# A change to a kernel

A Trainium2 kernel in Tile. Each change is traced through the code before it is run; then its result is given, and at the end why.

## The inputs

From the reference program:

~~~python
kernel_name = 'mk_xattn_ffn_d4_seqx_r8_94c0ba'
~~~

The reference program's inputs, by name, type and shape:

~~~text
x: float32 [32, 64, 128]
ctx_1024: float32 [32, 64, 128]
L0_xattn_ln1_g: float32 [128]
L0_xattn_ln1_b: float32 [128]
L0_xattn_ln2_g: float32 [128]
L0_xattn_ln2_b: float32 [128]
L0_xattn_Wq: float32 [128, 1024]
L0_xattn_Wkv: float32 [128, 2048]
L0_xattn_Wo: float32 [1024, 128]
L0_ffn_ln_gamma: float32 [128]
L0_ffn_ln_beta: float32 [128]
L0_ffn_fc1_q: int32 [128, 512]
L0_ffn_fc1_scales: float32 [1, 512]
L0_ffn_fc1_bias: float32 [512]
L0_ffn_fc2_q: int32 [512, 128]
L0_ffn_fc2_scales: float32 [4, 128]
L0_ffn_fc2_bias: float32 [128]
L1_xattn_Wq: float32 [128, 128]
L1_xattn_bq: float32 [128]
L1_xattn_Wk: float32 [128, 128]
L1_xattn_bk: float32 [128]
L1_xattn_Wv: float32 [128, 128]
L1_xattn_bv: float32 [128]
L1_xattn_Wo: float32 [128, 128]
L1_xattn_bo: float32 [128]
L1_ffn_w_r1: float32 [128, 32]
L1_ffn_b_r1: float32 [32]
L1_ffn_w_r2: float32 [32, 8]
L1_ffn_b_r2: float32 [8]
L1_ffn_w_h1: float32 [128, 32]
L1_ffn_b_h1: float32 [32]
L1_ffn_w_h2: float32 [32, 1]
L1_ffn_b_h2: float32 [1]
L1_ffn_expert_w1: float32 [8, 256, 64]
L1_ffn_expert_b1: float32 [8, 64]
L1_ffn_expert_w2: float32 [8, 64, 384]
L1_ffn_expert_b2: float32 [8, 384]
L1_ffn_w_s1: float32 [256, 64]
L1_ffn_b_s1: float32 [64]
L1_ffn_w_s2: float32 [64, 384]
L1_ffn_b_s2: float32 [384]
L1_ffn_shared_weight: float32 []
L1_ffn_w_f1: float32 [128, 256]
L1_ffn_b_f1: float32 [256]
L1_ffn_w_f2: float32 [256, 128]
L1_ffn_b_f2: float32 [128]
L1_ffn_integration_weight: float32 [128]
L1_ffn_mu: float32 [128]
L2_xattn_Wq: float32 [128, 128]
L2_xattn_bq: float32 [128]
L2_xattn_Wk: float32 [128, 128]
L2_xattn_bk: float32 [128]
L2_xattn_Wv: float32 [128, 128]
L2_xattn_bv: float32 [128]
L2_xattn_Wo: float32 [128, 128]
L2_xattn_bo: float32 [128]
L2_ffn_W_in: float32 [128, 512]
L2_ffn_b_in: float32 [512]
L2_ffn_W_out: float32 [512, 128]
L2_ffn_b_out: float32 [128]
L3_xattn_Wq: float32 [128, 128]
L3_xattn_bq: float32 [128]
L3_xattn_Wk: float32 [128, 128]
L3_xattn_bk: float32 [128]
L3_xattn_Wv: float32 [128, 128]
L3_xattn_bv: float32 [128]
L3_xattn_Wo: float32 [128, 128]
L3_xattn_bo: float32 [128]
L3_ffn_gate_w: float32 [8, 128]
L3_ffn_weight: float32 [8, 128, 128]
~~~

## The kernel

This version passes the check below.

~~~python
import math
from contextlib import ExitStack
from types import SimpleNamespace
import numpy as np
import concourse.bass as bass
import concourse.tile as tile
from concourse import bass_isa, mybir
from concourse._compat import with_exitstack
from concourse.masks import make_identity
F32 = mybir.dt.float32
I32 = mybir.dt.int32
AF = mybir.ActivationFunctionType
ALU = mybir.AluOpType
AX = mybir.AxisListType
P = 128
NT = 16
NG = 4
GT = 4
GN = GT * P
UT = 2
UN = UT * P
S = 64
EPS = 1e-5
NEG = -1.0e30
ROUND = 12582912.0
DT = 0.1
NE = 9
COLS = [
    ("L0_xattn_ln1_g", 1), ("L0_xattn_ln1_b", 1), ("L0_xattn_ln2_g", 1), ("L0_xattn_ln2_b", 1),
    ("L0_ffn_ln_gamma", 1), ("L0_ffn_ln_beta", 1), ("L0_ffn_fc1_bias", 4), ("L0_ffn_fc2_bias", 1),
    ("L1_xattn_bq", 1), ("L1_xattn_bk", 1), ("L1_xattn_bv", 1), ("L1_xattn_bo", 1),
    ("L1_ffn_b_r1", 1), ("L1_ffn_b_r2", 1), ("L1_ffn_b_h1", 1), ("L1_ffn_w_h2", 1), ("L1_ffn_b_h2", 1),
    ("L1_ffn_expert_b1", 4), ("L1_ffn_b_s1", 1), ("L1_ffn_expert_b2", 24), ("L1_ffn_b_s2", 3),
    ("L1_ffn_shared_weight", 1), ("L1_ffn_b_f1", 2), ("L1_ffn_b_f2", 1),
    ("L1_ffn_integration_weight", 1), ("L1_ffn_mu", 1),
    ("L2_xattn_bq", 1), ("L2_xattn_bk", 1), ("L2_xattn_bv", 1), ("L2_xattn_bo", 1),
    ("L2_ffn_b_in", 4), ("L2_ffn_b_out", 1),
    ("L3_xattn_bq", 1), ("L3_xattn_bk", 1), ("L3_xattn_bv", 1), ("L3_xattn_bo", 1),
]
COL_AT = {}
for _name, _n in COLS:
    COL_AT[_name] = sum(n for _, n in COLS[: len(COL_AT)])
NCOL = sum(n for _, n in COLS)
SINGLE = ("L1_ffn_b_h2", "L1_ffn_shared_weight")
def col(K, name, i=0):
    at = COL_AT[name] + i
    return K.cols[:, at : at + 1]
def wide(K, shape, name):
    return K.ps.tile(shape, F32, tag="wide", name=name, bufs=3)
def narrow(K, shape, name):
    return K.ps.tile(shape, F32, tag="narrow", name=name, bufs=2)
def ln_stats(K, pool, xg):
    nc = K.nc
    n = xg.shape[1]
    st = pool.tile([P, n, 6], F32, name="ln_st")
    mv = pool.tile([P, n, 2], F32, name="ln_mv")
    for t in range(n):
        nc.vector.bn_stats(st[:, t, :], xg[:, t, :])
        nc.vector.bn_aggr(mv[:, t, :], st[:, t, :])
    rs = pool.tile([P, n], F32, name="ln_rs")
    nc.vector.tensor_scalar(rs, mv[:, :, 1], EPS, None, ALU.add)
    rstd = pool.tile([P, n], F32, name="ln_rstd")
    nc.gpsimd.tensor_tensor(rstd, rs, K.neghalf.to_broadcast([P, n]), ALU.pow)
    return mv, rstd
def ln_twice(K, pool, mv, rstd):
    nc = K.nc
    v2 = pool.tile([P, GT], F32, name="ln_v2")
    nc.vector.tensor_tensor(v2, mv[:, :, 1], rstd, ALU.mult)
    nc.vector.tensor_tensor(v2, v2, rstd, ALU.mult)
    nc.vector.tensor_scalar(v2, v2, EPS, None, ALU.add)
    r2 = pool.tile([P, GT], F32, name="ln_r2")
    nc.gpsimd.tensor_tensor(r2, v2, K.neghalf.to_broadcast([P, GT]), ALU.pow)
    nc.vector.tensor_tensor(r2, r2, rstd, ALU.mult)
    return r2
def ln_apply(K, out, xg, mv, rstd):
    for t in range(xg.shape[1]):
        K.nc.vector.tensor_scalar(
            out[:, t, :], xg[:, t, :], mv[:, t, 0:1], rstd[:, t : t + 1], ALU.subtract, ALU.mult
        )
def normed(K, pool, xg, name):
    mv, rstd = ln_stats(K, pool, xg)
    xn = pool.tile(list(xg.shape), F32, name=name)
    ln_apply(K, xn, xg, mv, rstd)
    return xn
def turned(K, src, name):
    ps = narrow(K, [P, src.shape[1] * P], name)
    for t in range(src.shape[1]):
        K.nc.tensor.transpose(ps[:, t * P : (t + 1) * P], src[:, t, :], K.ident)
    return ps
def softmax(K, pool, src, mask, n, k, sub_engine, name):
    nc = K.nc
    e = pool.tile([P, n, k], F32, name=f"{name}_e")
    if mask is not None:
        nc.vector.tensor_tensor(e, src, mask.unsqueeze(1).to_broadcast([P, n, k]), ALU.add)
        src = e
    nm = pool.tile([P, n], F32, name=f"{name}_nm")
    nc.vector.tensor_reduce(nm, src, AX.X, ALU.max, negate=True)
    sub_engine.tensor_tensor(e, src, nm.unsqueeze(2).to_broadcast([P, n, k]), ALU.add)
    nc.scalar.activation(e, e, AF.Exp)
    rs = pool.tile([P, n], F32, name=f"{name}_rs")
    nc.vector.tensor_reduce(rs, e, AX.X, ALU.add)
    nc.vector.reciprocal(rs, rs)
    return e, rs
def bias_row(K, pool, terms, name):
    nc = K.nc
    ps = narrow(K, [P, P], f"{name}_ps")
    for i, (vec, mat) in enumerate(terms):
        nc.tensor.matmul(
            ps, vec.to_broadcast([P, P]), mat, start=(i == 0), stop=(i == len(terms) - 1)
        )
    row = pool.tile([P, P], F32, name=name)
    nc.vector.tensor_copy(row, ps)
    return row
def top2(K, pool, lg, below, name):
    nc = K.nc
    n = lg.shape[1]
    full = [P, n, 8]
    hots, tops = [], []
    for i in range(2):
        m = pool.tile([P, n], F32, name=f"{name}_m{i}")
        nc.vector.tensor_reduce(m, lg, AX.X, ALU.max)
        s = pool.tile(full, F32, name=f"{name}_s{i}")
        nc.vector.tensor_tensor(s, lg, m.unsqueeze(2).to_broadcast(full), ALU.is_equal)
        nc.vector.tensor_tensor(s, s, K.rank.unsqueeze(1).to_broadcast(full), ALU.mult)
        ms = pool.tile([P, n], F32, name=f"{name}_ms{i}")
        nc.vector.tensor_reduce(ms, s, AX.X, ALU.max)
        hot = pool.tile(full, F32, name=f"{name}_hot{i}")
        nc.vector.tensor_tensor(hot, s, ms.unsqueeze(2).to_broadcast(full), ALU.is_equal)
        if i == 0:
            rest = pool.tile(full, F32, name=f"{name}_rest")
            nc.vector.scalar_tensor_tensor(rest, hot, below, lg, ALU.mult, ALU.add)
            lg = rest
        hots.append(hot)
        tops.append(m)
    return hots, tops
def constants(K, pool):
    nc = K.nc
    K.ident = pool.tile([P, P], F32, name="ident")
    make_identity(nc, K.ident)
    K.neghalf = pool.tile([P, 1], F32, name="neghalf")
    nc.vector.memset(K.neghalf, -0.5)
    K.pair_mask = pool.tile([P, P], F32, name="pair_mask")
    nc.vector.memset(K.pair_mask, NEG)
    for b in range(2):
        nc.vector.memset(K.pair_mask[b * S : (b + 1) * S, b * S : (b + 1) * S], 0.0)
    K.causal = pool.tile([P, S], F32, name="causal")
    K.outside = pool.tile([P, S], F32, name="outside")
    nc.gpsimd.memset(K.causal, 0.0)
    nc.gpsimd.memset(K.outside, 0.0)
    for b in range(2):
        half = slice(b * S, (b + 1) * S)
        nc.gpsimd.affine_select(
            out=K.causal[half, :], in_=K.causal[half, :], compare_op=ALU.is_ge, fill=NEG,
            base=0, pattern=[[-1, S]], channel_multiplier=1,
        )
        for sign in (1, -1):
            nc.gpsimd.affine_select(
                out=K.outside[half, :], in_=K.outside[half, :], compare_op=ALU.is_ge, fill=1.0,
                base=16, pattern=[[-sign, S]], channel_multiplier=sign,
            )
    K.head = pool.tile([P, 16], F32, name="head")
    nc.gpsimd.memset(K.head, 1.0)
    nc.gpsimd.affine_select(
        out=K.head, in_=K.head, compare_op=ALU.is_ge, fill=0.0,
        base=0, pattern=[[-8, 16]], channel_multiplier=1,
    )
    nc.gpsimd.affine_select(
        out=K.head, in_=K.head, compare_op=ALU.is_ge, fill=0.0,
        base=7, pattern=[[8, 16]], channel_multiplier=-1,
    )
    K.parity = pool.tile([P, P], F32, name="parity")
    nc.vector.memset(K.parity, 0.0)
    by_head = K.parity.rearrange("p (j r d) -> p j r d", r=2, d=8)
    for r in range(2):
        nc.vector.memset(by_head[r * S : (r + 1) * S, :, r, :], 1.0)
    K.rank = pool.tile([P, 8], F32, name="rank")
    for e in range(8):
        nc.vector.memset(K.rank[:, e : e + 1], float(8 - e))
def context(K):
    K.ctxT = []
    for g in range(NG):
        ps = turned(K, K.ctx[g], "ctx_ps")
        ct = K.const.tile([P, GN], F32, name=f"ctxT{g}")
        K.nc.scalar.copy(ct, ps)
        K.ctxT.append(ct)
def l0_xattn(K):
    with (
        K.tc.tile_pool(name="l0x_g", bufs=2, reuse_waits="tile") as gp,
        K.tc.tile_pool(name="l0x_t", bufs=2, reuse_waits="tile") as tp,
    ):
        for g in range(NG):
            nc = K.nc
            xg = K.x[g]
            kv = gp.tile([P, 2 * GT, 2 * S], F32, name="kv")
            cn = normed(K, gp, K.ctx[g], "cn")
            ps = turned(K, cn, "cn_ps")
            nc.vector.tensor_scalar(
                kv[:, :, 0:S], ps.rearrange("p (b s) -> p b s", s=S),
                col(K, "L0_xattn_ln1_g"), col(K, "L0_xattn_ln1_b"), ALU.mult, ALU.add,
            )
            mv, rstd = ln_stats(K, gp, xg)
            r12 = ln_twice(K, gp, mv, rstd)
            lat = gp.tile([P, GT, P], F32, name="lat")
            ln_apply(K, lat, xg, mv, r12)
            ps = turned(K, lat, "lat_ps")
            nc.vector.tensor_scalar(
                kv[:, :, S : 2 * S], ps.rearrange("p (b s) -> p b s", s=S),
                col(K, "L0_xattn_ln2_g"), col(K, "L0_xattn_ln2_b"), ALU.mult, ALU.add,
            )
            for t in range(GT):
                l0_xattn_tile(K, tp, kv[:, 2 * t : 2 * t + 2, :], xg[:, t, :])
def l0_xattn_tile(K, tp, kv, x):
    nc = K.nc
    qT = tp.tile([P, 8, P], F32, name="qT")
    ps = wide(K, [P, 8, P], "q_ps")
    for c in range(8):
        nc.tensor.matmul(
            ps[:, c, :].rearrange("p (b s) -> p b s", s=S),
            K.Wq[:, c * P : (c + 1) * P], kv[:, :, S : 2 * S], start=True, stop=True,
        )
    nc.scalar.activation(qT, ps, AF.Copy, scale=1.0 / math.sqrt(64.0))
    kT = tp.tile([P, 8, 2 * P], F32, name="kT")
    kvf = kv.rearrange("p b s -> p (b s)")
    for hf in range(2):
        ps = wide(K, [P, 4, 2 * P], "k_ps")
        for j in range(4):
            c = hf * 4 + j
            nc.tensor.matmul(
                ps[:, j, :], K.Wkv[:, c * P : (c + 1) * P], kvf, start=True, stop=True
            )
        nc.scalar.copy(kT[:, hf * 4 : hf * 4 + 4, :], ps)
    vs = []
    for b in range(2):
        ps = wide(K, [P, 1024], "v_ps")
        for n in range(2):
            nc.tensor.matmul(
                ps[:, n * 512 : (n + 1) * 512], kv[:, b, :],
                K.Wkv[:, 1024 + n * 512 : 1024 + (n + 1) * 512], start=True, stop=True,
            )
        v = tp.tile([P, 1024], F32, name=f"v{b}")
        nc.vector.tensor_copy(v, ps)
        vs.append(v)
    o = tp.tile([P, 16, S], F32, name="o")
    for hf in range(2):
        ps = wide(K, [P, 2, 4, P], "s_ps")
        for j in range(4):
            for r in range(2):
                rows = slice(r * S, (r + 1) * S)
                for b in range(2):
                    nc.tensor.matmul(
                        ps[b * S : (b + 1) * S, r, j, :],
                        qT[rows, hf * 4 + j, b * S : (b + 1) * S],
                        kT[rows, hf * 4 + j, b * P : (b + 1) * P],
                        start=True, stop=True,
                    )
        e, rs = softmax(K, tp, ps.rearrange("p r j k -> p (r j) k"), None, 8, P, nc.vector, "s0")
        ps = wide(K, [P, 8, P], "p_ps")
        for i in range(8):
            nc.tensor.transpose(ps[:, i, :], e[:, i, :], K.ident)
        pT = tp.tile([P, 8, P], F32, name="pT")
        nc.scalar.copy(pT, ps)
        po = narrow(K, [P, 4, 2, S], "o_ps")
        for j in range(4):
            for r in range(2):
                h = (hf * 4 + j) * 2 + r
                for b in range(2):
                    nc.tensor.matmul(
                        po[b * S : (b + 1) * S, j, r, :],
                        pT[:, r * 4 + j, b * S : (b + 1) * S],
                        vs[b][:, h * S : (h + 1) * S],
                        start=True, stop=True,
                    )
        nc.vector.tensor_tensor(
            o[:, hf * 8 : hf * 8 + 8, :].rearrange("p (j r) d -> p j r d", r=2), po,
            rs.rearrange("p (r j) -> p j r", r=2).unsqueeze(3).to_broadcast([P, 4, 2, S]), ALU.mult,
        )
    ps = wide(K, [P, 8, P], "oT_ps")
    for c in range(8):
        nc.tensor.transpose(ps[:, c, :], o[:, 2 * c : 2 * c + 2, :].rearrange("p h d -> p (h d)"), K.ident)
    oT = tp.tile([P, 8, P], F32, name="oT")
    nc.scalar.copy(oT, ps)
    ps = narrow(K, [P, P], "wo_ps")
    for c in range(8):
        nc.tensor.matmul(ps, oT[:, c, :], K.Wo[:, c, :], start=(c == 0), stop=(c == 7))
    nc.vector.tensor_tensor(x, ps, x, ALU.add)
def l0_ffn(K):
    nc = K.nc
    with (
        K.tc.tile_pool(name="l0f_w", bufs=1, reuse_waits="tile") as wp,
        K.tc.tile_pool(name="l0f", bufs=2, reuse_waits="tile") as gp,
    ):
        w1 = wp.tile([P, 512], F32, name="w1")
        nc.vector.tensor_scalar(w1, K.fc1_q, -128.0, None, ALU.add)
        nc.vector.tensor_tensor(w1, w1, K.fc1_s, ALU.mult)
        w2 = wp.tile([P, 4, P], F32, name="w2")
        nc.vector.tensor_scalar(w2, K.fc2_q, -128.0, 0.5, ALU.add, ALU.mult)
        nc.vector.tensor_tensor(w2, w2, K.fc2_s, ALU.mult)
        b2 = bias_row(K, wp, [(col(K, "L0_ffn_fc2_bias"), K.ident)], "b2")
        nc.vector.tensor_scalar(b2, b2, 0.5, None, ALU.mult)
        for g in range(NG):
            xg = K.x[g]
            mv, rstd = ln_stats(K, gp, xg)
            r12 = ln_twice(K, gp, mv, rstd)
            xn = gp.tile([P, GT, P], F32, name="xn")
            ln_apply(K, xn, xg, mv, rstd)
            h = gp.tile([P, GT, P], F32, name="h")
            ln_apply(K, h, xg, mv, r12)
            ps = turned(K, h, "h_ps")
            hT = gp.tile([P, GN], F32, name="hT")
            nc.vector.tensor_scalar(
                hT, ps, col(K, "L0_ffn_ln_gamma"), col(K, "L0_ffn_ln_beta"), ALU.mult, ALU.add
            )
            yT = gp.tile([P, 4, GN], F32, name="yT")
            for c in range(4):
                ps = wide(K, [P, GN], "y_ps")
                nc.tensor.matmul(ps, w1[:, c * P : (c + 1) * P], hT, start=True, stop=True)
                nc.scalar.activation(yT[:, c, :], ps, AF.Silu, bias=col(K, "L0_ffn_fc1_bias", c))
            nc.gpsimd.tensor_tensor(xn, xn, b2.unsqueeze(1).to_broadcast([P, GT, P]), ALU.add)
            nc.gpsimd.tensor_tensor(xg, xg, xn, ALU.add)
            ps = narrow(K, [P, GT, P], "z_ps")
            for t in range(GT):
                for c in range(4):
                    nc.tensor.matmul(
                        ps[:, t, :], yT[:, c, t * P : (t + 1) * P], w2[:, c, :],
                        start=(c == 0), stop=(c == 3),
                    )
            nc.vector.tensor_tensor(xg, ps, xg, ALU.add)
def l1_xattn(K):
    nc = K.nc
    w = K.w["L1_xattn"]
    with (
        K.tc.tile_pool(name="l1x_w", bufs=1, reuse_waits="tile") as wp,
        K.tc.tile_pool(name="l1x", bufs=2, reuse_waits="tile") as gp,
    ):
        bo = bias_row(K, wp, [(col(K, "L1_xattn_bv"), w["Wo"]), (col(K, "L1_xattn_bo"), K.ident)], "l1_bo")
        for g in range(NG):
            xg = K.x[g]
            qn = normed(K, gp, xg, "qn")
            ps = turned(K, qn, "qn_ps")
            qnT = gp.tile([P, GN], F32, name="qnT")
            nc.scalar.copy(qnT, ps)
            ps = wide(K, [P, GN], "q1_ps")
            nc.tensor.matmul(ps, w["Wq"], qnT, start=True, stop=True)
            qT = gp.tile([P, GN], F32, name="q1T")
            nc.vector.tensor_scalar(
                qT, ps, col(K, "L1_xattn_bq"), 1.0 / math.sqrt(128.0), ALU.add, ALU.mult
            )
            ps = wide(K, [P, GN], "k1_ps")
            nc.tensor.matmul(ps, w["Wk"], K.ctxT[g], start=True, stop=True)
            kT = gp.tile([P, GN], F32, name="k1T")
            nc.scalar.activation(kT, ps, AF.Identity, bias=col(K, "L1_xattn_bk"))
            ps = wide(K, [P, GT, P], "v1_ps")
            for t in range(GT):
                nc.tensor.matmul(
                    ps[:, t, :], K.ctxT[g][:, t * P : (t + 1) * P], w["Wv"], start=True, stop=True
                )
            v = gp.tile([P, GT, P], F32, name="v1")
            nc.scalar.copy(v, ps)
            ps = narrow(K, [P, GT, P], "s1_ps")
            for t in range(GT):
                cols = slice(t * P, (t + 1) * P)
                nc.tensor.matmul(ps[:, t, :], qT[:, cols], kT[:, cols], start=True, stop=True)
            e, rs = softmax(K, gp, ps, K.pair_mask, GT, P, nc.vector, "s1")
            ps = turned(K, e, "p1_ps")
            pT = gp.tile([P, GN], F32, name="p1T")
            nc.scalar.copy(pT, ps)
            ps = narrow(K, [P, GT, P], "o1_ps")
            for t in range(GT):
                nc.tensor.matmul(ps[:, t, :], pT[:, t * P : (t + 1) * P], v[:, t, :], start=True, stop=True)
            o = gp.tile([P, GT, P], F32, name="o1")
            for t in range(GT):
                nc.vector.scalar_tensor_tensor(
                    o[:, t, :], ps[:, t, :], rs[:, t : t + 1], qn[:, t, :], ALU.mult, ALU.add
                )
            project(K, gp, o, w["Wo"], bo, xg)
def project(K, gp, o, wo, bo, xg):
    nc = K.nc
    ps = turned(K, o, "oT_ps")
    oT = gp.tile([P, GN], F32, name="prT")
    nc.scalar.copy(oT, ps)
    nc.gpsimd.tensor_tensor(xg, xg, bo.unsqueeze(1).to_broadcast([P, GT, P]), ALU.add)
    ps = narrow(K, [P, GT, P], "pr_ps")
    for t in range(GT):
        nc.tensor.matmul(ps[:, t, :], oT[:, t * P : (t + 1) * P], wo, start=True, stop=True)
    nc.vector.tensor_tensor(xg, ps, xg, ALU.add)
def l1_ffn(K):
    nc = K.nc
    with (
        K.tc.tile_pool(name="l1f_w", bufs=1, reuse_waits="tile") as wp,
        K.tc.tile_pool(name="l1f_s", bufs=2, reuse_waits="tile") as sp,
        K.tc.tile_pool(name="l1f_g", bufs=2, reuse_waits="tile") as gp,
        K.tc.tile_pool(name="l1f_e", bufs=2, reuse_waits="tile") as ep,
    ):
        C = SimpleNamespace(wp=wp, sp=sp, gp=gp, ep=ep)
        C.half = wp.tile([P, NCOL], F32, name="half_cols")
        nc.vector.tensor_scalar(C.half, K.cols, 0.5, None, ALU.mult)
        at = COL_AT["L1_ffn_shared_weight"]
        C.sw = wp.tile([P, 1], F32, name="sw")
        nc.scalar.activation(C.sw, C.half[:, at : at + 1], AF.Tanh)
        nc.vector.tensor_scalar(C.sw, C.sw, 0.5, 0.5, ALU.mult, ALU.add)
        C.rw = wp.tile([P, 1], F32, name="rw")
        nc.vector.tensor_scalar(C.rw, C.sw, -1.0, 1.0, ALU.mult, ALU.add)
        at = COL_AT["L1_ffn_b_r2"]
        C.br2 = bias_row(K, wp, [(K.cols[:, at : at + 1], K.ident)], "br2")
        for g in range(NG):
            for u in range(GT // UT):
                l1_ffn_unit(K, C, K.x[g][:, u * UT : (u + 1) * UT, :])
def l1_half(C, name, i=0):
    at = COL_AT[name] + i
    return C.half[:, at : at + 1]
def l1_expert(K, e):
    if e < 8:
        rows = slice((e % 2) * S, (e % 2) * S + S)
        return rows, e // 2, K.w2e[rows, e // 2, :], ("L1_ffn_expert_b2", 3 * e)
    rows = slice(0, S)
    return rows, 4, K.ws2[rows, :], ("L1_ffn_b_s2", 0)
def sum_experts(engine, t):
    engine.tensor_tensor(t[:, 0:4, :], t[:, 0:4, :], t[:, 4:8, :], ALU.add)
    engine.tensor_tensor(t[:, 0:2, :], t[:, 0:2, :], t[:, 2:4, :], ALU.add)
    engine.tensor_tensor(t[:, 0, :], t[:, 0, :], t[:, 1, :], ALU.add)
    engine.tensor_tensor(t[:, 0, :], t[:, 0, :], t[:, 8, :], ALU.add)
    return t[:, 0, :]
def l1_ffn_unit(K, C, xg):
    nc, sp, gp, ep = K.nc, C.sp, C.gp, C.ep
    xn = normed(K, gp, xg, "xf")
    ps = turned(K, xn, "xf_ps")
    xT = gp.tile([P, UN], F32, name="xT")
    nc.vector.tensor_copy(xT, ps)
    ps = narrow(K, [32, UN], "r_ps")
    nc.tensor.matmul(ps, K.w_r1, xT, start=True, stop=True)
    hr = gp.tile([32, UN], F32, name="hr")
    nc.scalar.activation(hr, ps, AF.Gelu, bias=col(K, "L1_ffn_b_r1")[0:32, :])
    ps = narrow(K, [P, UT, 8], "lg_ps")
    for t in range(UT):
        nc.tensor.matmul(ps[:, t, :], hr[:, t * P : (t + 1) * P], K.w_r2, start=True, stop=True)
    full = [P, UT, 8]
    lg = sp.tile(full, F32, name="lg")
    nc.vector.tensor_tensor(lg, ps, C.br2[:, 0:8].unsqueeze(1).to_broadcast(full), ALU.add)
    nm = sp.tile([P, UT], F32, name="lg_nm")
    nc.vector.tensor_reduce(nm, lg, AX.X, ALU.max, negate=True)
    nc.vector.tensor_tensor(lg, lg, nm.unsqueeze(2).to_broadcast(full), ALU.add)
    nc.scalar.activation(lg, lg, AF.Exp)
    (hot1, hot2), (p1, p2) = top2(K, sp, lg, -2.0, "rt")
    nc.vector.tensor_tensor(p1, p1, p2, ALU.add)
    nc.vector.reciprocal(p1, p1)
    nc.vector.tensor_scalar(p1, p1, C.rw, None, ALU.mult)
    nc.vector.tensor_tensor(hot1, hot1, hot2, ALU.add)
    nc.vector.tensor_tensor(hot1, hot1, lg, ALU.mult)
    wt = sp.tile([P, UT, NE], F32, name="wt")
    nc.vector.tensor_tensor(wt[:, :, 0:8], hot1, p1.unsqueeze(2).to_broadcast(full), ALU.mult)
    nc.vector.tensor_copy(wt[:, :, 8], C.sw.to_broadcast([P, UT]))
    wb = ep.tile([P, NE, UN], F32, name="wb")
    for e in range(NE):
        ps = narrow(K, [P, UN], "wb_ps")
        for t in range(UT):
            nc.tensor.matmul(
                ps[:, t * P : (t + 1) * P], wt[:, t, e : e + 1].to_broadcast([P, P]), K.ident,
                start=True, stop=True,
            )
        nc.scalar.copy(wb[:, e, :], ps)
    vT = None
    for it in range(2):
        hT = gp.tile([P, 5, UN], F32, name="hT")
        parts = [xT] if vT is None else [xT, vT]
        for c in range(5):
            m = P if c < 4 else S
            ps = narrow(K, [P, UN], "h1_ps")
            for k, part in enumerate(parts):
                w1 = K.w1e[:, k, c * P : (c + 1) * P] if c < 4 else K.ws1[:, k, :]
                nc.tensor.matmul(ps[:m, :], w1, part, start=(k == 0), stop=(k == len(parts) - 1))
            b1 = col(K, "L1_ffn_expert_b1", c) if c < 4 else col(K, "L1_ffn_b_s1")
            nc.scalar.activation(hT[:m, c, :], ps[:m, :], AF.Gelu, bias=b1[:m, :])
        ab = ep.tile([P, NE, UN], F32, name="ab")
        be = ep.tile([P, NE, UN], F32, name="be")
        tg = ep.tile([P, NE, UN], F32, name="tg")
        ta = ep.tile([P, NE, UN], F32, name="ta") if it else None
        for e in range(NE):
            rows, c, w2, (bias, at) = l1_expert(K, e)
            ps = wide(K, [P, 2, UN], "bg_ps")
            for i in range(2):
                nc.tensor.matmul(
                    ps[:, i, :], w2[:, (1 + i) * P : (2 + i) * P], hT[rows, c, :], start=True, stop=True
                )
            nc.vector.tensor_scalar(be[:, e, :], ps[:, 0, :], col(K, bias, at + 1), 0.0, ALU.add, ALU.max)
            nc.scalar.activation(ab[:, e, :], ps[:, 0, :], AF.Abs, bias=col(K, bias, at + 1))
            nc.scalar.activation(tg[:, e, :], ps[:, 1, :], AF.Tanh, bias=l1_half(C, bias, at + 2), scale=0.5)
            if it:
                ps = narrow(K, [P, UN], "a_ps")
                nc.tensor.matmul(ps, w2[:, 0:P], hT[rows, c, :], start=True, stop=True)
                nc.scalar.activation(ta[:, e, :], ps, AF.Tanh, bias=l1_half(C, bias, at), scale=0.5)
        nc.scalar.activation(ab, ab, AF.Exp, scale=-1.0)
        nc.scalar.activation(ab, ab, AF.Ln, bias=1.0)
        nc.vector.tensor_tensor(be, be, ab, ALU.add)
        err = gp.tile([P, UN], F32, name="err")
        nc.vector.tensor_scalar(err, xT, col(K, "L1_ffn_mu"), None, ALU.subtract)
        step = gp.tile([P, UN], F32, name="step")
        xnext = gp.tile([P, UN], F32, name="xnext")
        if it == 0:
            nc.vector.tensor_tensor(ab, be, wb, ALU.mult)
            nc.vector.scalar_tensor_tensor(tg, tg, 1.0, ab, ALU.add, ALU.mult)
            s2 = sum_experts(nc.vector, tg)
            nc.vector.tensor_tensor(step, s2, err, ALU.mult)
            nc.vector.scalar_tensor_tensor(xnext, step, -0.5 * DT, xT, ALU.mult, ALU.add)
            s1 = sum_experts(nc.gpsimd, ab)
            vT = gp.tile([P, UN], F32, name="vT")
            nc.vector.scalar_tensor_tensor(vT, s1, -1.0, err, ALU.mult, ALU.mult)
        else:
            nc.vector.scalar_tensor_tensor(tg, tg, 1.0, wb, ALU.add, ALU.mult)
            nc.vector.scalar_tensor_tensor(ta, ta, 1.0, tg, ALU.add, ALU.mult)
            nc.vector.tensor_tensor(be, be, tg, ALU.mult)
            s1 = sum_experts(nc.gpsimd, ta)
            s2 = sum_experts(nc.vector, be)
            nc.vector.tensor_tensor(step, s2, err, ALU.mult)
            nc.vector.scalar_tensor_tensor(xnext, step, -0.5 * DT, xT, ALU.mult, ALU.add)
            nc.vector.tensor_tensor(step, s1, vT, ALU.mult)
            nc.vector.scalar_tensor_tensor(xnext, step, 0.25 * DT, xnext, ALU.mult, ALU.add)
        ps = narrow(K, [32, UN], "h_ps")
        nc.tensor.matmul(ps, K.w_h1, xnext, start=True, stop=True)
        hh = gp.tile([32, UN], F32, name="hh")
        nc.scalar.activation(hh, ps, AF.Gelu, bias=col(K, "L1_ffn_b_h1")[0:32, :])
        ps = narrow(K, [P, UN], "halt_ps")
        nc.tensor.matmul(ps, col(K, "L1_ffn_w_h2")[0:32, :].to_broadcast([32, P]), hh, start=True, stop=True)
        halt = gp.tile([P, UN], F32, name="halt")
        nc.scalar.activation(halt, ps, AF.Tanh, bias=l1_half(C, "L1_ffn_b_h2"), scale=0.5)
        f1 = gp.tile([P, 2, UN], F32, name="f1")
        for c in range(2):
            ps = narrow(K, [P, UN], "f1_ps")
            nc.tensor.matmul(ps, K.w_f1[:, c * P : (c + 1) * P], xnext, start=True, stop=True)
            nc.scalar.activation(f1[:, c, :], ps, AF.Gelu, bias=col(K, "L1_ffn_b_f1", c))
        ps = narrow(K, [P, UN], "f2_ps")
        for c in range(2):
            nc.tensor.matmul(ps, K.w_f2[:, c, :], f1[:, c, :], start=(c == 0), stop=(c == 1))
        ref = gp.tile([P, UN], F32, name="ref")
        nc.vector.tensor_scalar(
            ref, ps, col(K, "L1_ffn_b_f2"), l1_half(C, "L1_ffn_integration_weight"), ALU.add, ALU.mult
        )
        nc.vector.scalar_tensor_tensor(ref, halt, 1.0, ref, ALU.add, ALU.mult)
        xi = gp.tile([P, UN], F32, name="xi")
        nc.vector.tensor_tensor(xi, xT, ref, ALU.add)
        xT = xi
    ps = narrow(K, [P, UT, P], "xo_ps")
    for t in range(UT):
        nc.tensor.transpose(ps[:, t, :], xT[:, t * P : (t + 1) * P], K.ident)
    nc.vector.tensor_tensor(xg, ps, xg, ALU.add)
def heads_xattn(K, block, mask):
    nc = K.nc
    w = K.w[f"{block}_xattn"]
    with (
        K.tc.tile_pool(name=f"{block}x_w", bufs=1, reuse_waits="tile") as wp,
        K.tc.tile_pool(name=f"{block}x", bufs=2, reuse_waits="tile") as gp,
        K.tc.tile_pool(name=f"{block}x_t", bufs=2, reuse_waits="tile") as tp,
    ):
        bo = bias_row(
            K, wp, [(col(K, f"{block}_xattn_bv"), w["Wo"]), (col(K, f"{block}_xattn_bo"), K.ident)], "hx_bo"
        )
        for g in range(NG):
            xg = K.x[g]
            qn = normed(K, gp, xg, "hqn")
            ps = turned(K, qn, "hqn_ps")
            qnT = gp.tile([P, GN], F32, name="hqnT")
            nc.scalar.copy(qnT, ps)
            ps = wide(K, [P, GN], "hq_ps")
            nc.tensor.matmul(ps, w["Wq"], qnT, start=True, stop=True)
            qT = gp.tile([P, GN], F32, name="hqT")
            nc.vector.tensor_scalar(
                qT, ps, col(K, f"{block}_xattn_bq"), 1.0 / math.sqrt(8.0), ALU.add, ALU.mult
            )
            ps = wide(K, [P, GN], "hk_ps")
            nc.tensor.matmul(ps, w["Wk"], K.ctxT[g], start=True, stop=True)
            kT = gp.tile([P, GN], F32, name="hkT")
            nc.scalar.activation(kT, ps, AF.Identity, bias=col(K, f"{block}_xattn_bk"))
            twice = gp.tile([P, 2 * GT, 2, S], F32, name="ctx2")
            nc.gpsimd.tensor_copy(
                twice,
                K.ctxT[g].rearrange("p (b s) -> p b s", s=S).unsqueeze(2).to_broadcast([P, 2 * GT, 2, S]),
            )
            vb = gp.tile([P, 2 * GT, P], F32, name="hvb")
            for hf in range(2):
                ps = narrow(K, [P, GT, P], "hv_ps")
                for i in range(GT):
                    both = twice[:, hf * GT + i, :, :].rearrange("p r s -> p (r s)")
                    nc.tensor.matmul(ps[:, i, :], both, w["Wv"], start=True, stop=True)
                nc.vector.tensor_tensor(
                    vb[:, hf * GT : (hf + 1) * GT, :], ps,
                    K.parity.unsqueeze(1).to_broadcast([P, GT, P]), ALU.mult,
                )
            o = gp.tile([P, GT, P], F32, name="ho")
            for t in range(GT):
                ps = wide(K, [P, 16, S], "hs_ps")
                for b in range(2):
                    cols = slice((2 * t + b) * S, (2 * t + b + 1) * S)
                    kb = tp.tile([P, 16, S], F32, name=f"kb{b}")
                    nc.gpsimd.tensor_tensor(
                        kb, kT[:, cols].unsqueeze(1).to_broadcast([P, 16, S]),
                        K.head.unsqueeze(2).to_broadcast([P, 16, S]), ALU.mult,
                    )
                    for n in range(2):
                        nc.tensor.matmul(
                            ps[b * S : (b + 1) * S, n * 8 : (n + 1) * 8, :], qT[:, cols],
                            kb[:, n * 8 : (n + 1) * 8, :], start=True, stop=True,
                        )
                e, rs = softmax(K, tp, ps, mask, 16, S, nc.vector, "hs")
                ps = wide(K, [P, 8, P], "hp_ps")
                for j in range(8):
                    nc.tensor.transpose(
                        ps[:, j, :], e[:, 2 * j : 2 * j + 2, :].rearrange("p h k -> p (h k)"), K.ident
                    )
                pT = tp.tile([P, 8, P], F32, name="hpT")
                nc.scalar.copy(pT, ps)
                po = narrow(K, [P, P], "ho_ps")
                for b in range(2):
                    for j in range(8):
                        nc.tensor.matmul(
                            po[b * S : (b + 1) * S, j * 16 : (j + 1) * 16],
                            pT[:, j, b * S : (b + 1) * S],
                            vb[:, 2 * t + b, j * 16 : (j + 1) * 16],
                            start=True, stop=True,
                        )
                nc.vector.tensor_tensor(
                    o[:, t, :].rearrange("p (h d) -> p h d", d=8),
                    po.rearrange("p (h d) -> p h d", d=8),
                    rs.unsqueeze(2).to_broadcast([P, 16, 8]), ALU.mult,
                )
            project(K, gp, o, w["Wo"], bo, xg)
def l2_xattn(K):
    heads_xattn(K, "L2", K.causal)
def l3_xattn(K):
    heads_xattn(K, "L3", K.outside)
def quantise(K, t, scale, inverse, top):
    nc = K.nc
    nc.vector.tensor_scalar(t, t, scale, ROUND, ALU.mult, ALU.add)
    nc.vector.tensor_scalar(t, t, ROUND, float(top), ALU.subtract, ALU.min)
    nc.vector.tensor_scalar(t, t, float(-top - 1), inverse, ALU.max, ALU.mult)
def scales(K, pool, amax, n, top, name):
    nc = K.nc
    nc.vector.tensor_scalar(amax, amax, 1e-8, None, ALU.max)
    sc = pool.tile([P, n], F32, name=f"{name}_sc")
    nc.vector.reciprocal(sc, amax)
    nc.vector.tensor_scalar(sc, sc, float(top), None, ALU.mult)
    inv = pool.tile([P, n], F32, name=f"{name}_inv")
    nc.vector.reciprocal(inv, sc)
    return sc, inv
def global_amax(K, pool, per_group, name):
    nc = K.nc
    one = pool.tile([P, 1], F32, name=f"{name}_one")
    nc.vector.tensor_reduce(one, per_group, AX.X, ALU.max)
    out = pool.tile([P, 1], F32, name=f"{name}_all")
    nc.gpsimd.partition_all_reduce(out, one, P, bass_isa.ReduceOp.max)
    return out
def l2_ffn(K):
    nc = K.nc
    with (
        K.tc.tile_pool(name="l2f_w", bufs=1, reuse_waits="tile") as wp,
        K.tc.tile_pool(name="l2f", bufs=2, reuse_waits="tile") as gp,
    ):
        for t, name in ((K.W_inT, "wi"), (K.W_out, "wo")):
            amax = wp.tile([P, 4], F32, name=f"{name}_amax")
            nc.vector.tensor_reduce(amax, t, AX.X, ALU.max, apply_absolute_value=True)
            sc, inv = scales(K, wp, amax, 4, 127, name)
            for c in range(4):
                quantise(K, t[:, c, :], sc[:, c : c + 1], inv[:, c : c + 1], 127)
        w_in = wp.tile([P, 512], F32, name="w_in")
        ps = narrow(K, [P, 512], "wi_ps")
        for c in range(4):
            nc.tensor.transpose(ps[:, c * P : (c + 1) * P], K.W_inT[:, c, :], K.ident)
        nc.vector.tensor_copy(w_in, ps)
        bo = bias_row(K, wp, [(col(K, "L2_ffn_b_out"), K.ident)], "l2_bo")
        am = wp.tile([P, NG], F32, name="x_am")
        xns = []
        for g in range(NG):
            mv, rstd = ln_stats(K, gp, K.x[g])
            xn = wp.tile([P, GT, P], F32, name=f"l2_xn{g}")
            ln_apply(K, xn, K.x[g], mv, rstd)
            nc.vector.tensor_reduce(am[:, g : g + 1], xn, AX.XY, ALU.max, apply_absolute_value=True)
            nc.gpsimd.tensor_tensor(K.x[g], K.x[g], bo.unsqueeze(1).to_broadcast([P, GT, P]), ALU.add)
            xns.append(xn)
        sc, inv = scales(K, wp, global_amax(K, wp, am, "x"), 1, 32767, "x")
        am = wp.tile([P, NG], F32, name="h_am")
        hs = []
        for g in range(NG):
            quantise(K, xns[g], sc, inv, 32767)
            ps = turned(K, xns[g], "xq_ps")
            xT = gp.tile([P, GN], F32, name="xqT")
            nc.scalar.copy(xT, ps)
            h = wp.tile([P, 4, GN], F32, name=f"l2_h{g}")
            for c in range(4):
                ps = wide(K, [P, GN], "l2h_ps")
                nc.tensor.matmul(ps, w_in[:, c * P : (c + 1) * P], xT, start=True, stop=True)
                nc.scalar.activation(h[:, c, :], ps, AF.Gelu, bias=col(K, "L2_ffn_b_in", c))
            nc.vector.tensor_reduce(am[:, g : g + 1], h, AX.XY, ALU.max, apply_absolute_value=True)
            hs.append(h)
        sc, inv = scales(K, wp, global_amax(K, wp, am, "h"), 1, 32767, "h")
        for g in range(NG):
            ps = narrow(K, [P, GT, P], "l2o_ps")
            quantise(K, hs[g], sc, inv, 32767)
            for t in range(GT):
                for c in range(4):
                    nc.tensor.matmul(
                        ps[:, t, :], hs[g][:, c, t * P : (t + 1) * P], K.W_out[:, c, :],
                        start=(c == 0), stop=(c == 3),
                    )
            nc.vector.tensor_tensor(K.x[g], ps, K.x[g], ALU.add)
def l3_ffn(K):
    nc = K.nc
    full = [P, GT, 8]
    with (
        K.tc.tile_pool(name="l3f", bufs=2, reuse_waits="tile") as gp,
        K.tc.tile_pool(name="l3f_t", bufs=2, reuse_waits="tile") as tp,
    ):
        for g in range(NG):
            xg = K.x[g]
            xn = normed(K, gp, xg, "l3_xn")
            ps = turned(K, xn, "l3_ps")
            xT = gp.tile([P, GN], F32, name="l3_xT")
            nc.scalar.copy(xT, ps)
            ps = narrow(K, full, "l3_lg")
            for t in range(GT):
                nc.tensor.matmul(ps[:, t, :], xT[:, t * P : (t + 1) * P], K.gate, start=True, stop=True)
            lg = gp.tile(full, F32, name="l3_lgs")
            nc.vector.tensor_copy(lg, ps)
            (hot1, hot2), (m1, m2) = top2(K, gp, lg, NEG, "l3t")
            e2 = gp.tile([P, GT], F32, name="l3_e2")
            nc.vector.tensor_tensor(e2, m2, m1, ALU.subtract)
            nc.scalar.activation(e2, e2, AF.Exp)
            den = gp.tile([P, GT], F32, name="l3_den")
            nc.vector.tensor_scalar(den, e2, 1.0, None, ALU.add)
            nc.vector.reciprocal(den, den)
            nc.vector.tensor_tensor(hot2, hot2, e2.unsqueeze(2).to_broadcast(full), ALU.mult)
            nc.vector.tensor_tensor(hot1, hot1, hot2, ALU.add)
            nc.vector.tensor_tensor(hot1, hot1, den.unsqueeze(2).to_broadcast(full), ALU.mult)
            for t in range(GT):
                ps = wide(K, [P, 8, P], "l3_eo")
                for n in range(2):
                    nc.tensor.matmul(
                        ps[:, n * 4 : (n + 1) * 4, :].rearrange("p e h -> p (e h)"),
                        xT[:, t * P : (t + 1) * P], K.W3[:, n * 512 : (n + 1) * 512], start=True, stop=True,
                    )
                y = tp.tile([P, 8, P], F32, name="l3_y")
                nc.vector.tensor_tensor(
                    y, ps, hot1[:, t, :].unsqueeze(2).to_broadcast([P, 8, P]), ALU.mult
                )
                nc.gpsimd.tensor_tensor(y[:, 0:4, :], y[:, 0:4, :], y[:, 4:8, :], ALU.add)
                nc.gpsimd.tensor_tensor(y[:, 0:2, :], y[:, 0:2, :], y[:, 2:4, :], ALU.add)
                nc.vector.tensor_tensor(y[:, 0, :], y[:, 0, :], y[:, 1, :], ALU.add)
                nc.vector.tensor_tensor(xg[:, t, :], xg[:, t, :], y[:, 0, :], ALU.add)
FIRST = [l0_xattn, l0_ffn]
LATER = [l1_xattn, l1_ffn, l2_xattn, l2_ffn, l3_xattn, l3_ffn]
@with_exitstack
def fused_kernel(ctx: ExitStack, tc: tile.TileContext, ins: dict, out: bass.AP):
    nc = tc.nc
    K = SimpleNamespace(nc=nc, tc=tc, w={})
    const = K.const = ctx.enter_context(tc.tile_pool(name="const", bufs=1))
    K.ps = ctx.enter_context(tc.tile_pool(name="ps", bufs=2, space=bass.MemoryType.PSUM))
    def load(pool, name, shape, src, dt=F32):
        t = pool.tile(shape, dt, name=name)
        nc.sync.dma_start(t, src)
        return t
    def tokens(ap, g):
        return ap[g * GN : (g + 1) * GN, :].rearrange("(t p) d -> p t d", p=P)
    K.x = [None] * NG
    K.ctx = [None] * NG
    with tc.tile_pool(name="first", bufs=1) as first:
        K.x[0] = load(const, "x0", [P, GT, P], tokens(ins["x"], 0))
        K.ctx[0] = load(first, "ctx0", [P, GT, P], tokens(ins["ctx_1024"], 0))
        K.cols = load(const, "cols", [P, NCOL], ins["cols"])
        K.Wq = load(first, "Wq", [P, 1024], ins["L0_xattn_Wq"])
        K.Wkv = load(first, "Wkv", [P, 2048], ins["L0_xattn_Wkv"])
        K.Wo = load(first, "Wo", [P, 8, P], ins["L0_xattn_Wo"].rearrange("(c p) d -> p c d", p=P))
        for g in range(1, NG):
            K.x[g] = load(const, f"x{g}", [P, GT, P], tokens(ins["x"], g))
            K.ctx[g] = load(first, f"ctx{g}", [P, GT, P], tokens(ins["ctx_1024"], g))
        K.fc1_q = load(first, "fc1_q", [P, 512], ins["L0_ffn_fc1_q"], I32)
        K.fc1_s = load(first, "fc1_s", [P, 512], ins["L0_ffn_fc1_scales"].partition_broadcast(P))
        K.fc2_q = load(first, "fc2_q", [P, 4, P], ins["L0_ffn_fc2_q"].rearrange("(c p) d -> p c d", p=P), I32)
        K.fc2_s = load(first, "fc2_s", [P, 4, P], ins["L0_ffn_fc2_scales"].partition_broadcast(P))
        def attention(block):
            K.w[f"{block}_xattn"] = {
                n: load(const, f"{block}_{n}", [P, P], ins[f"{block}_xattn_{n}"]) for n in ("Wq", "Wk", "Wv", "Wo")
            }
        def chunks(ap):
            return ap.rearrange("(c p) n -> p c n", p=P)
        attention("L1")
        K.w_r1 = load(const, "w_r1", [P, 32], ins["L1_ffn_w_r1"])
        K.w_r2 = load(const, "w_r2", [32, 8], ins["L1_ffn_w_r2"])
        K.w1e = load(const, "w1e", [P, 2, 512], chunks(ins["L1_ffn_expert_w1"]))
        K.ws1 = load(const, "ws1", [P, 2, S], chunks(ins["L1_ffn_w_s1"]))
        K.w2e = load(const, "w2e", [P, 4, 384], chunks(ins["L1_ffn_expert_w2"]))
        K.ws2 = load(const, "ws2", [S, 384], ins["L1_ffn_w_s2"])
        K.w_h1 = load(const, "w_h1", [P, 32], ins["L1_ffn_w_h1"])
        K.w_f1 = load(const, "w_f1", [P, 256], ins["L1_ffn_w_f1"])
        K.w_f2 = load(const, "w_f2", [P, 2, P], chunks(ins["L1_ffn_w_f2"]))
        attention("L2")
        K.W_inT = load(const, "W_inT", [P, 4, P], chunks(ins["L2_ffn_W_in"]))
        K.W_out = load(const, "W_out", [P, 4, P], chunks(ins["L2_ffn_W_out"]))
        attention("L3")
        K.gate = load(const, "gate", [P, 8], ins["L3_ffn_gate_w"])
        K.W3 = load(const, "W3", [P, 1024], ins["L3_ffn_weight"])
        constants(K, const)
        context(K)
        for layer in FIRST:
            layer(K)
    for layer in LATER:
        layer(K)
    for g in range(NG):
        nc.sync.dma_start(tokens(out, g), K.x[g])
def _arranged(inputs):
    a = {k: np.asarray(v) for k, v in inputs.items()}
    rows = []
    for name, n in COLS:
        v = a[name].reshape(-1)
        if name in SINGLE:
            v = np.broadcast_to(v, (P,))
        full = np.zeros((n * P,), np.float32)
        full[: v.size] = v
        rows.append(full.reshape(n, P))
    out = {"cols": np.concatenate(rows).T}
    for name in ("x", "ctx_1024"):
        out[name] = a[name].reshape(NT * P, P)
    for name in (
        "L0_xattn_Wq", "L0_xattn_Wkv", "L0_xattn_Wo", "L0_ffn_fc1_q", "L0_ffn_fc2_q", "L0_ffn_fc2_scales",
        "L1_ffn_w_r1", "L1_ffn_w_r2", "L1_ffn_w_s1", "L1_ffn_w_s2", "L1_ffn_w_h1", "L1_ffn_w_f1", "L1_ffn_w_f2",
        "L2_ffn_W_out",
    ):
        out[name] = a[name]
    out["L0_ffn_fc1_scales"] = a["L0_ffn_fc1_scales"].reshape(-1)
    for block in ("L1", "L2", "L3"):
        for n in ("Wq", "Wk", "Wv", "Wo"):
            out[f"{block}_xattn_{n}"] = a[f"{block}_xattn_{n}"].T
    out["L1_ffn_expert_w1"] = a["L1_ffn_expert_w1"].transpose(1, 0, 2).reshape(2 * P, 512)
    out["L1_ffn_expert_w2"] = a["L1_ffn_expert_w2"].reshape(512, 384)
    out["L2_ffn_W_in"] = a["L2_ffn_W_in"].T
    out["L3_ffn_gate_w"] = a["L3_ffn_gate_w"].T
    out["L3_ffn_weight"] = a["L3_ffn_weight"].transpose(1, 0, 2).reshape(P, 8 * P)
    return {k: np.ascontiguousarray(v) for k, v in out.items()}
def kernel(**inputs):
    import concourse.bacc as _bacc
    from concourse.bass_utils import run_bass_kernel_spmd as _run
    nc = _bacc.Bacc("TRN2", target_bir_lowering=False, num_devices=1)
    arrays = {f"in_{k}": v for k, v in _arranged(inputs).items()}
    ins = {
        k[3:]: nc.dram_tensor(k, v.shape, mybir.dt.from_np(v.dtype), kind="ExternalInput").ap()
        for k, v in arrays.items()
    }
    out = nc.dram_tensor("out", (NT * P, P), F32, kind="ExternalOutput").ap()
    with tile.TileContext(nc) as tc:
        fused_kernel(tc, ins, out)
    r = _run(nc, [arrays], core_ids=[0])
    return r.results[0]["out"].reshape(32, S, P)
~~~

## The check

Each version is built for the chip and then run in the instruction-level simulator with its race detector on. The run must end, and the outputs must be finite and agree with the reference within bounds. A version can fail by a data race, a semaphore race, a deadlock, NaN or inf, wrong values, a read of memory that it has not written, or a refusal by the build. The simulator fills memory that was never written with NaN and refuses most reads of bytes that still belong to an earlier tile. Tile gives a tile its slot at its first write; tiles of one tag take their slots in the order in which the code first writes them, while other ready work may be reordered; a deadlock over slots is found when the kernel is built.

## Change 1, to the kernel above

~~~diff
--- before.py
+++ after.py
@@ -17,7 +17,7 @@
 NG = 4
 GT = 4
 GN = GT * P
-UT = 2
+UT = 4
 UN = UT * P
 S = 64
 EPS = 1e-5
@@ -388,8 +388,8 @@
     with (
         K.tc.tile_pool(name="l1f_w", bufs=1, reuse_waits="tile") as wp,
         K.tc.tile_pool(name="l1f_s", bufs=2, reuse_waits="tile") as sp,
-        K.tc.tile_pool(name="l1f_g", bufs=2, reuse_waits="tile") as gp,
-        K.tc.tile_pool(name="l1f_e", bufs=2, reuse_waits="tile") as ep,
+        K.tc.tile_pool(name="l1f_g", bufs=1, reuse_waits="tile") as gp,
+        K.tc.tile_pool(name="l1f_e", bufs=1, reuse_waits="tile") as ep,
     ):
         C = SimpleNamespace(wp=wp, sp=sp, gp=gp, ep=ep)
         C.half = wp.tile([P, NCOL], F32, name="half_cols")
~~~

### Trace

1. Diff, in order.
   - Hunk 1: `UT = 4`, so `UN = 512`. It widens every tile in `l1_ffn_unit`, changes the PSUM shapes under tags "wide" and "narrow", and leaves `GT // UT` = 1 unit per group.
   - Hunk 2: pools `l1f_g` and `l1f_e` go from `bufs=2` to `bufs=1`, so each tag there (`xT`, `hT`, `err`, `xi`, `wb`, `ab`, ...) owns one slot. `l1f_s` stays at two.

2. PSUM size and the matmul limit. "narrow" tiles such as `narrow(K, [P, UN], "wb_ps")` become 512 × 4 = 2048 bytes, one bank. `wide(K, [P, 2, UN], "bg_ps")` becomes 4096 bytes, two banks, equal to the existing `[P, 8, P]` wide tiles. The total stays 3 × 2 + 2 × 1 = 8 banks. `ps[:, i, :]` now starts at byte 0 or 2048, so each matmul fills exactly one bank. The Trainium skill's PSUM page limits a matmul output to 512 fp32 in one bank, and 512 is met.

3. Accumulation flags. `h1_ps` and `f2_ps` each hold one group over the bank, with `start` on the first matmul only. `wb_ps`, `lg_ps` and `xo_ps` write disjoint columns in complete groups, so clearing written-bits costs no partial sum.

4. SBUF size. `l1f_e`: five tags of 9 × 512 × 4 = 18432 bytes, once, give 92160; before, 9216 × 5 × 2 = 92160. The unit-wide tiles of `l1f_g` likewise double in size and halve in count; together they are about 37 KB. `l1f_s` grows by roughly a kilobyte. Const is near 48 KB, so the phase needs about 180 KB against some 208 KB usable. Space is ample.

5. Indices. The loop `for u in range(GT // UT)` runs u = 0 only, slice `0:4` of a four-tile group. `turned` yields `[P, 512]`, matching `xT`. `xo_ps` is `[P, 4, P]`, matching `xg`. Every token is covered once.

6. Single slots in `l1f_e`. At it = 0 `ab`, `be`, `tg` are written; `be` is last read by the product into `ab`, and `ab` and `tg` are then summed, their last reads being `s1`, `s2` in `step` and `vT`. At it = 1 new `ab`, `be`, `tg` are first written by the expert loop. Does any it = 1 writer feed an it = 0 reader? `vT` and `xnext` of it = 0 need only the old tiles, so the old ones can be released first. `wb` and `ta` occur once per unit. These tags only serialise.

7. Single slots in `l1f_g`, tags written once per trip. `hT`: the old tile's last reader is the it = 0 expert matmul, before the new write. `err`: last read by `vT` at it = 0. `step`, `xnext`, `hh`, `halt`, `f1`, `ref`: all readers fall inside their own trip. `vT` and `xT` are allocated once per unit; `xT` (the tag) is last read by the first `xi` add. None of these needs two live versions.

8. Tag `xi`. Is an old version still live when the new one is first written? Trip it = 0: `xi = gp.tile([P, UN], F32, name="xi")`, `nc.vector.tensor_tensor(xi, xT, ref, ALU.add)`, then `xT = xi`. The name `xT` now denotes the first `xi` tile, occupying the only slot of tag `xi`. Trip it = 1: a second `xi` tile is created, and its first write is `nc.vector.tensor_tensor(xi, xT, ref, ALU.add)`, with `xT` being the first `xi`.

9. Following that: the second tile takes its slot at this write, so it waits for the first tile's release. The release depends on every accessor of the first tile, and this very add is one of them. The instruction thus waits for itself. No reordering helps, as the read and the write are in one instruction; two slots formerly kept both versions. This occurs at g = 0, in the first unit.

10. The remaining end: `xo_ps` transposes read the second `xi`, which never gets a slot; later groups are never reached.

11. Weighing: size, banks, flags and indices close. The sole fault is the cycle over tag `xi`, certain on every schedule and met while the kernel is being built, ahead of any numeric result. The forecast is a deadlock over slots.

Verdict before the run: it deadlocks (chance of passing: 3 in 100).

### Result

The version deadlocked.

~~~text
DeadlockException: Deadlock detected!
Tile xf_4582 (needed by I-4583, InstTensorScalarPtr from kernel.py::77) is waiting for a slot of tag 'xf' (without tag= or offset=, a tile's tag is its name) of pool 'l1f_g' (bufs=1); all of that tag's slots are held by xf_4184.
Tile ln_mv_4967 (needed by I-4969, InstBNStatsAggregate from kernel.py::59) is waiting for a slot of tag 'ln_mv' (without tag= or offset=, a tile's tag is its name) of pool 'l1f_g' (bufs=1); all of that tag's slots are held by ln_mv_4569.
Tile xi_4162 (needed by I-4163, InstTensorTensor from kernel.py::539) is waiting for a slot of tag 'xi' (without tag= or offset=, a tile's tag is its name) of pool 'l1f_g' (bufs=1); all of that tag's slots are held by xi_4011.
If the tiles on a line above must be live at the same time, raise bufs= for their tag or give some of them another tag.
  line 845, in kernel: with tile.TileContext(nc) as tc:
~~~

## Trying a fix

Steps 8 and 9 found it. The third line is that cycle: xi_4162 needs a slot for its add, I-4163, while xi_4011, which the add reads, holds the only one. The xf and ln_mv lines are later units queued behind. Tag 'xi' needs two slots.

~~~diff
--- before.py
+++ after.py
@@ -536,5 +536,5 @@
         )
         nc.vector.scalar_tensor_tensor(ref, halt, 1.0, ref, ALU.add, ALU.mult)
-        xi = gp.tile([P, UN], F32, name="xi")
+        xi = gp.tile([P, UN], F32, name="xi", bufs=2)
         nc.vector.tensor_tensor(xi, xT, ref, ALU.add)
         xT = xi
~~~

With two slots the second add writes beside the tile it reads, and that read frees the first slot for the next unit. The other single-slot tags have their old readers before the new first write. The second slot costs 2048 bytes per partition, taking the phase to roughly 183 KB of about 208 KB. PSUM stays at eight banks. The remaining risk is a second slot cycle that the first one hid, which looks unlikely. Chance of passing: 93 in 100.

The patched version passed the check.

The pass confirms that a second `xi` slot removes the deadlock and that no other slot cycle was hidden behind it. It also bears out the values at `UT = 4`, in simulation; the patched version was not run on a chip. The patch cures the fault and gives up 2048 bytes per partition, with every other tag of `l1f_g` and `l1f_e` still at `bufs=1`. The code shows no second place to mend.

## Why change 1 failed

A tile takes its slot at its first write, and the tile that holds the slot is freed after all its accessors. An instruction that reads the old tile of a tag and makes the first write to the new one therefore needs both slots at once. This is Tile's slot rule, and the message agrees with it. Before the change, `bufs=2` on `l1f_g` protected the add.

On a chip. The build stops while the instructions are being ordered, so no program exists and nothing reaches a chip.

The trace in hindsight. Steps 8 and 9 decided it: the second `xi` is first written by the instruction that reads the first, with one slot.

Step 10 goes too far in "later groups are never reached". The message shows `xf_4184` already holding a slot, and `xf_4582` and `ln_mv_4967` waiting, so the normalisations of later groups had been ordered in part.

Recounted and correct: 8 PSUM banks, 92160 bytes for `l1f_e`, 36864 bytes for the unit-wide tiles of `l1f_g` before the patch, about 47.8 KB of const. The patched version raises the 36864 to 38912.

To carry over. When a pool is cut to `bufs=1`, look for any tag where the instruction that first writes the new tile also accesses the previous tile, or where some other access of the previous tile has to wait for that write. A renamed loop-carried variable such as `xT = xi` can hide either case. With more slots, ask the same of the tile whose slot the new one must take.
